# A change to a kernel

A Trainium2 kernel in Tile for eight cores. Each change is traced through the code before it is run; then its result is given, and at the end why.

## The inputs

From the reference program:

~~~python
kernel_name = 'mk_adaln_d1_jaxref_r8_8e0eb6'
~~~

The reference program's inputs, by name, type and shape, before any split over the cores:

~~~text
L0_attn_x: bfloat16 [8, 512, 128]
L0_attn_Wq: bfloat16 [128, 128]
L0_attn_bq: bfloat16 [128]
L0_attn_Wk: bfloat16 [128, 128]
L0_attn_bk: bfloat16 [128]
L0_attn_Wv: bfloat16 [128, 128]
L0_attn_bv: bfloat16 [128]
L0_attn_Wo: bfloat16 [128, 128]
L0_attn_bo: bfloat16 [128]
L0_attn_Wpk: bfloat16 [128, 128]
L0_attn_bpk: bfloat16 [128]
L0_attn_Wpq: bfloat16 [128, 128]
L0_attn_bpq: bfloat16 [128]
L0_attn_rel_emb: bfloat16 [128, 128]
L0_ffn_gate_w: bfloat16 [8, 128]
L0_ffn_expert_gate: bfloat16 [8, 352, 128]
L0_ffn_expert_up: bfloat16 [8, 352, 128]
L0_ffn_expert_down: bfloat16 [8, 128, 352]
L0_ffn_shared_gate: bfloat16 [352, 128]
L0_ffn_shared_up: bfloat16 [352, 128]
L0_ffn_shared_down: bfloat16 [128, 352]
L0_c: bfloat16 [8, 128]
L0_wmod: bfloat16 [128, 768]
~~~

## The kernel

This version passes the check below.

~~~python
import math
import numpy as np
import ml_dtypes
import concourse.bass as bass
import concourse.tile as tile
from concourse import mybir
from concourse.kernels.custom_comms.mesh import tile_mesh_allgather_device
BF = mybir.dt.bfloat16
F32 = mybir.dt.float32
AF = mybir.ActivationFunctionType
ALU = mybir.AluOpType
S = 1.0 / math.sqrt(24.0)
EPS = 1e-5
CORES = ("core_a", "core_b", "hbm")
G8 = [list(range(8))]
def input_shard_spec():
    return {"L0_attn_x": (CORES, None, None), "L0_c": (CORES, None)}
def _consts():
    p = np.arange(128)
    c = np.zeros((128, NC16), np.float32)
    c[:, 0:128] = np.eye(128)
    for w_ in range(2):
        z = c[:, 128 + 256 * w_:384 + 256 * w_].reshape(128, 16, 16)
        z[p, p // 8, p % 8] = 1.0
    c[:, 640:656] = (p[:, None] // 8 == np.arange(16)[None, :])
    f = c[:, 656:]
    f[:, 0:16] = (15 - p[:, None] // 8 == np.arange(16)[None, :])
    for j in range(2):
        for v in range(3):
            rows = p % 16 < 8
            if v < 2:
                rows = rows | (p % 16 == 8 + 2 * v) | (p % 16 == 9 + 2 * v)
            f[:, 16 + 3 * j + v] = ((p // 16) % 2 == j) & rows
    f[:, 22] = ((p % 16 == 8) | (p % 16 == 10))
    f[:, 23] = ((p % 16 == 9) | (p % 16 == 11))
    f[:, 24] = -0.5
    f[:, 25] = np.where(p < 32, 1.0, 0.0)
    f[:, 26] = np.where(p < 32, 0.0, 1.0)
    f[:, 32:40] = np.arange(8)[None, :]
    for r in range(128):
        f[32 * (r // 32) + 8, 40 + r] = 1.0
    return c.astype(ml_dtypes.bfloat16)
NC16 = 656 + 168
FAR = [(0, 192, 448, 0, 0), (2, 448, 512, 0, 0), (1, 320, 512, 0, 0), (2, 0, 192, 64, 1), (1, 0, 64, 192, 1), (3, 64, 320, 0, 1)]
BAND = [(0, 448, 512, 0, 0), (2, 192, 448, 0, 2), (0, 0, 192, 64, 2), (3, 320, 512, 0, 2), (1, 64, 320, 0, 2), (3, 0, 64, 192, 1)]
E = 384
def kernel(tc, ins, outs):
    nc = tc.nc
    out = outs[0]
    V, A, PE, GP, SP = nc.vector, nc.scalar, nc.tensor, nc.gpsimd, nc.sync
    c16d = nc.inline_tensor(_consts(), name="c16d")
    with tc.sbuf_pool(name="sb", bufs=1) as sb, tc.sbuf_pool(name="wk", bufs=3) as wk, \
            tc.psum_pool(name="pss", bufs=3) as pss, tc.psum_pool(name="psw", bufs=2) as psw, \
            tc.tile_pool(name="dr", bufs=1, space=bass.MemoryType.DRAM) as drp, tc.manual_schedule():
        def S2():
            return pss.tile([128, 2, 512], F32, tag="s", name="s")
        def W(dt=F32):
            return psw.tile([128, 512], dt, tag="w", name="w")
        def bias(i, n, eng):
            eng.dma_start(out=brow[:, i, :], in_=ins["L0_attn_" + n].rearrange("(o d) -> o d", o=1))
        nat = {n: sb.tile([128, 128], BF, name="nat" + n) for n in ("Wpk", "Wpq", "rel_emb", "Wq", "Wk", "Wv", "Wo")}
        def ldw(n, eng):
            eng.dma_start(out=nat[n][:], in_=ins["L0_attn_" + n][:, :])
        xt = sb.tile([128, 4, 128], BF, name="xt")
        brow = sb.tile([1, 6, 128], BF, name="brow")
        c16 = sb.tile([128, NC16], BF, name="c16")
        ccol = sb.tile([128, 1], BF, name="ccol")
        wmod = sb.tile([128, 768], BF, name="wmod")
        gwn = sb.tile([8, 128], BF, name="gwn")
        SP.dma_start(out=xt[:], in_=ins["L0_attn_x"][0].rearrange("(p t) d -> p t d", t=4))
        A.dma_start(out=c16[:], in_=c16d[:, :])
        ldw("rel_emb", SP)
        A.dma_start(out=ccol[:], in_=ins["L0_c"][:, :].rearrange("o k -> k o"))
        ldw("Wpk", SP)
        A.dma_start(out=wmod[:], in_=ins["L0_wmod"][:, :])
        ldw("Wpq", SP)
        ldw("Wq", SP)
        ldw("Wk", SP)
        ldw("Wv", SP)
        ldw("Wo", SP)
        bias(4, "bv", SP)
        bias(5, "bo", SP)
        SP.dma_start(out=gwn[:], in_=ins["L0_ffn_gate_w"][:, :])
        bias(2, "bpk", GP)
        bias(3, "bpq", GP)
        bias(0, "bq", GP)
        bias(1, "bk", GP)
        ident = c16[:, 0:128]
        ones = sb.tile([1, 512], BF, name="ones")
        wrm = sb.tile([128, 512], BF, name="wrm")
        V.memset(wrm[:], 0.0)
        V.memset(ones[:], 1.0)
        def warm(n):
            pw = W()
            for i in range(n):
                PE.matmul(pw[:], wrm[:, 0:128], wrm[:], start=True, stop=True)
        warm(10)
        cf = sb.tile([128, 40], F32, name="cf")
        V.tensor_copy(cf[:], c16[:, 656:696])
        sm = cf[:, 0:16]
        V.tensor_scalar(cf[:, 25:26], cf[:, 25:26], S, cf[:, 26:27], op0=ALU.mult, op1=ALU.add)
        fmask = cf[:, 16:22]
        mva = sb.tile([128, 4, 2], F32, name="mva")
        mvb = sb.tile([128, 4, 2], F32, name="mvb")
        bst = sb.tile([128, 8, 6], F32, name="bst")
        rsa = sb.tile([128, 4], F32, name="rsa")
        rsb = sb.tile([128, 4], F32, name="rsb")
        def rstd(mv, rs):
            V.tensor_scalar(rs[:], mv[:, :, 1], EPS, None, op0=ALU.add)
            GP.tensor_tensor(rs[:], rs[:], cf[:, 24:25].to_broadcast([128, 4]), op=ALU.pow)
        for t in range(4):
            V.bn_stats(bst[:, t, :], xt[:, t, :])
        for t in range(4):
            V.bn_aggr(mva[:, t, :], bst[:, t, :])
        rstd(mva, rsa)
        th = sb.tile([128, 1], F32, name="th")
        sc = sb.tile([128, 1], F32, name="sc")
        scb = sb.tile([128, 128], BF, name="scb")
        A.activation(th[:], ccol[:], AF.Tanh, scale=0.5)
        V.tensor_scalar(th[:], th[:], 1.0, 0.5, op0=ALU.add, op1=ALU.mult)
        V.tensor_tensor(sc[:], th[:], ccol[:], op=ALU.mult)
        V.tensor_copy(scb[:], sc[:, 0:1].to_broadcast([128, 128]))
        def tr(srcs):
            ps = W(BF)
            for i, s_ in enumerate(srcs):
                PE.transpose(ps[:, i * 128:(i + 1) * 128], s_, ident)
            return ps
        p1 = tr([nat["rel_emb"][:], nat["Wpk"][:], nat["Wpq"][:]])
        wpT = sb.tile([128, 3, 128], BF, name="wpT")
        A.copy(wpT[:], p1[:, 0:384].rearrange("p (a c) -> p a c", a=3))
        relT = wpT[:, 0, :]
        relR = sb.tile([128, 128], BF, name="relR")
        V.tensor_copy(relR[:, 0:1], p1[:, 127:128])
        V.tensor_copy(relR[:, 1:128], p1[:, 0:128][:, 126::-1])
        pm = W()
        for i in range(4):
            PE.matmul(pm[:, i:i + 1], brow[:, i, :], ones[:, 0:1], start=True, stop=True)
        for j, blk in enumerate((0, 1, 3, 4)):
            PE.matmul(pm[:, 4 + j:5 + j], wmod[:, blk * 128:(blk + 1) * 128], scb[:, 0:1], start=True, stop=True)
        warm(1)
        bmf = sb.tile([128, 10], F32, name="bmf")
        bcol = sb.tile([128, 2], BF, name="bcol")
        V.tensor_copy(bmf[:, 0:8], pm[:, 0:8])
        mcol = bmf[:, 4:8]
        ends = sb.tile([128, 4], F32, name="ends")
        ext = sb.tile([128, 2, E], BF, name="ext")
        dre = drp.tile([2, 128 * E], BF, name="dre")
        RT = [sb.tile([128, 16, E], BF, name=f"RT{w_}") for w_ in range(2)]
        RK, RQ = RT
        pt = S2()
        for w_ in range(2):
            PE.matmul(pt[:, w_, 0:128], wpT[:, 1 + w_, :], relT if w_ == 0 else relR[:], start=True, stop=True)
        pgt = [S2(), S2()]
        for b in range(4):
            for w_ in range(2):
                PE.matmul(pgt[b // 2][32 * w_:32 * w_ + 32, b % 2, :], ones[:, 0:32], brow[:, w_, :].unsqueeze(1).to_broadcast([1, 4, 128]),
                          start=True, stop=False, skip_group_check=True)
        V.tensor_scalar(bmf[:, 8:9], bmf[:, 3:4], S, None, op0=ALU.mult)
        for w_ in range(2):
            ps = pt[:, w_, 0:128]
            mul = (1.0, S)[w_]
            bc = bmf[:, 2 + w_:3 + w_]
            V.tensor_scalar(ends[:, 2 * w_:2 * w_ + 2], ps[:, 0:128:127] if w_ == 0 else ps[:, 127::-127], bc, mul, op0=ALU.add, op1=ALU.mult)
            V.tensor_tensor(c16[:, 128 + 256 * w_:384 + 256 * w_].rearrange("p (h e) -> p h e", e=16)[:, :, 9 - w_:12 - w_:2],
                            c16[:, 640:656].unsqueeze(2).to_broadcast([128, 16, 2]),
                            ends[:, 2 * w_:2 * w_ + 2].unsqueeze(1).to_broadcast([128, 16, 2]), op=ALU.mult)
        V.tensor_copy(bcol[:], bmf[:, 0:2])
        V.tensor_scalar(bmf[:, 5:8:2], bmf[:, 5:8:2], 1.0, None, op0=ALU.add)
        Zq, Zk = c16[:, 128:384], c16[:, 384:640]
        pz = W()
        PE.matmul(pz[:, 0:256], nat["Wq"][:], Zq, start=True, stop=True)
        PE.matmul(pz[:, 256:512], nat["Wk"][:], Zk, start=True, stop=True)
        pad = sb.tile([128, 2, 16, 16], BF, name="pad")
        A.copy(pad[:], pz[:].rearrange("p (w h e) -> p w h e", w=2, h=16))
        pcol = W()
        for w_ in range(2):
            for X in range(2):
                PE.matmul(pcol[:, 2 * w_ + X:2 * w_ + X + 1], (Zq, Zk)[w_][:, X * 128:X * 128 + 128], bcol[:, w_:w_ + 1], start=True, stop=True)
        col = sb.tile([128, 4], F32, name="col")
        xn = sb.tile([128, 4, 128], BF, name="xn")
        for t in range(4):
            V.tensor_scalar(xn[:, t, :], xt[:, t, :], mva[:, t, 0:1], rsa[:, t:t + 1], op0=ALU.subtract, op1=ALU.mult)
        ph = tr([xn[:, t, :] for t in range(4)])
        hT = sb.tile([128, 512], BF, name="hT")
        V.tensor_scalar(hT[:].rearrange("c (p t) -> c t p", t=4), ph[:].rearrange("c (t p) -> c t p", t=4),
                        mcol[:, 1:2], mcol[:, 0:1], op0=ALU.mult, op1=ALU.add)
        V.tensor_scalar(col[:, 0:2], pcol[:, 0:2], S, cf[:, 22:23], op0=ALU.mult, op1=ALU.add)
        V.tensor_scalar(col[:, 2:4], pcol[:, 2:4], cf[:, 23:24], None, op0=ALU.add)
        for w_ in range(2):
            ps = pt[:, w_, 0:128]
            lo, hi = (0, 1) if w_ == 0 else (3, 2)
            A.activation(ext[:, w_, 0:128], ends[:, lo:lo + 1].to_broadcast([128, 128]), AF.Copy)
            A.activation(ext[:, w_, 256:384], ends[:, hi:hi + 1].to_broadcast([128, 128]), AF.Copy)
            A.activation(ext[:, w_, 128:256], ps, AF.Identity, scale=(1.0, S)[w_], bias=bmf[:, (2, 8)[w_]:(3, 9)[w_]])
            SP.dma_start(out=dre[w_].rearrange("(d h c) -> h d c", d=8, h=16), in_=ext[:, w_, :])
        gp_ = sb.tile([128, 16, 16, 8], BF, tag="gp", name="gp_")[0:64]
        for b in range(16):
            for w_ in range(2):
                PE.matmul(pgt[b // 8][32 * w_:32 * w_ + 32, b // 4 % 2, b % 4 * 128:b % 4 * 128 + 128], hT[:, b:512:16], pad[:, w_, :, 0:8],
                          start=False, stop=True, skip_group_check=True)
        for b4 in range(4):
            o_ = gp_[:, :, 12 - 4 * b4:16 - 4 * b4, :][:, :, ::-1, :]
            i_ = pgt[b4 // 2][0:64, b4 % 2, :].rearrange("a (b h d) -> a h b d", b=4, h=16)
            if b4 // 2:
                A.activation(o_, i_, AF.Copy, scale=cf[0:64, 25:26])
            else:
                V.tensor_scalar(o_, i_, cf[0:64, 25:26], None, op0=ALU.mult)
        def table_read(w_, X):
            src = dre[w_]
            n = 8 * E if X == 0 else 8 * E - 16
            SP.dma_start(out=RT[w_][:].rearrange("p h x -> p (h x)")[:, X * 8 * E:X * 8 * E + n],
                         in_=bass.AP(src.tensor, src.offset + (1 - w_) + X * 8 * E, [[1, 16], [16 * E, 8], [1, n]]))
        for X in range(2):
            for w_ in range(2):
                table_read(w_, X)
        qx = [sb.tile([128, 512], BF, name=f"q{X}") for X in range(2)]
        kx = [sb.tile([128, 512], BF, name=f"k{X}") for X in range(2)]
        kv = [sb.tile([128, 6, 512], BF, name=f"kv{X}") for X in range(2)]
        pqk = [None, None]
        def proj(X):
            pqk[X] = (W(), W())
            for w_ in range(2):
                PE.matmul(pqk[X][w_][:], pad[:, w_, X * 8:X * 8 + 8, :].rearrange("p h c -> p (h c)"), hT[:], start=True, stop=True)
        proj(0)
        A.activation(qx[0][:], pqk[0][0][:], AF.Identity, scale=S, bias=col[:, 0:1])
        V.tensor_scalar(kx[0][:], pqk[0][1][:], col[:, 2:3], None, op0=ALU.add)
        for jv in (0, 1, 3, 4):
            V.tensor_scalar(kv[0][:, jv, :], kx[0][:], fmask[:, jv:jv + 1], None, op0=ALU.mult)
        MK = sb.tile([128, 48, 256], BF, tag="MK", name="MK")
        vaug = sb.tile([128, 4, 16, 32], BF, name="vaug")
        for z in range(4):
            GP.memset(MK[:, 16 + 4 * z:20 + 4 * z, :].rearrange("p s x -> p (s x)").bitcast(F32), 0.0)
        GP.memset(vaug[:].bitcast(F32), 0.0)
        GP.memset(vaug[:, :, :, 8:9], 1.0)
        P = sb.tile([128, 16, 1024], BF, tag="P", name="P")
        pbt = {}
        def qk(ps, X, i, pieces, last):
            g, j = i // 2, i % 2
            for ip, (kt, q0, q1, col_, v) in enumerate(pieces):
                c0 = (kt % 2) * 256 + col_
                yield lambda ip=ip, kt=kt, q0=q0, q1=q1, c0=c0, v=v: PE.matmul(
                    ps[:, kt // 2, c0:c0 + q1 - q0], kv[X][32 * g:32 * g + 32, 3 * j + v, kt * 128:kt * 128 + 128],
                    qx[X][32 * g:32 * g + 32, q0:q1], start=(ip < 2), stop=last, skip_group_check=True)
        def zipped(*gens):
            for fs in zip(*gens):
                for f in fs:
                    f()
        def exp_far(ps, X, i):
            A.activation(P[:, X * 8 + i, :], ps[:].rearrange("p b x -> p (b x)"), AF.Exp)
        def pos(ps, X, i):
            h = X * 8 + i
            if (X, i // 4) not in pbt:
                pbt[X, i // 4] = wk.tile([128, 4, 1024], BF, tag="pb", name="pb", bufs=2)
            for B in range(2):
                for jj in range(16):
                    kts = [k for k in (2 * B, 2 * B + 1) if 0 <= 8 * k - 4 + jj < 32]
                    a0 = 8 * kts[0] - 4 + jj
                    o_ = ps[:, B, :].rearrange("p (k w) -> p k w", k=2)[:, kts[0] - 2 * B:kts[-1] + 1 - 2 * B, 16 * jj:16 * jj + 16]
                    r_ = MQ[:, :, h * 32 + a0:h * 32 + a0 + 8 * (len(kts) - 1) + 1:8].rearrange("p b k -> p k b")
                    PE.matmul(o_, RK[:, h, 240 - 16 * jj:368 - 16 * jj], r_, start=False, stop=False, skip_group_check=True)
            for kt in range(4):
                w0, w1 = (64 if kt == 0 else 0), (192 if kt == 3 else 256)
                for s in range(2):
                    for c in range(4):
                        x0 = 112 - 32 * c - 16 * s
                        PE.matmul(ps[32 * c:32 * c + 32, kt // 2, (kt % 2) * 256 + w0:(kt % 2) * 256 + w1],
                                  MK[:, 16 * s:16 * s + 32, h * 16 + 4 * kt + c], RQ[:, h, x0 + w0:x0 + w1],
                                  start=False, stop=True, skip_group_check=True)
            A.activation(pbt[X, i // 4][:, i % 4, :], ps[:].rearrange("p b x -> p (b x)"), AF.Exp)
        def far2(X, i, i2):
            pa, pb = S2(), S2()
            zipped(qk(pa, X, i, FAR, True), qk(pb, X, i2, FAR, True))
            exp_far(pa, X, i)
            exp_far(pb, X, i2)
        def band_far(X, i, X2, i2):
            pa, pb = S2(), S2()
            zipped(qk(pa, X, i, BAND, False), qk(pb, X2, i2, FAR, True))
            exp_far(pb, X2, i2)
            pos(pa, X, i)
        def band2(X, i, i2):
            pa, pb = S2(), S2()
            zipped(qk(pa, X, i, BAND, False), qk(pb, X, i2, BAND, False))
            pos(pa, X, i)
            pos(pb, X, i2)
        C = sb.tile([128, 2, 512], BF, name="C")
        MQ = sb.tile([128, 16, 512], BF, tag="MQ", name="MQ")
        for w_ in range(2):
            pc_ = W(BF)
            for h in range(16):
                PE.transpose(pc_[:, h * 32:h * 32 + 32], gp_[32 * w_:32 * w_ + 32, h].rearrange("a b d -> a (b d)"),
                             ident[32 * w_:32 * w_ + 32, 32 * w_:32 * w_ + 32])
            if w_ == 0:
                V.tensor_copy(C[:, 0, :], pc_[:])
            else:
                V.tensor_copy(C[:, 1, :].rearrange("p (s x) -> p x s", s=2), pc_[:].rearrange("p (x s) -> p x s", s=2))
        p2 = tr([nat["Wv"][:]])
        wvT = sb.tile([128, 128], BF, name="wvT")
        V.tensor_copy(wvT[:], p2[:, 0:128])
        far2(0, 0, 2)
        def exp_q(X, b):
            V.tensor_scalar(MQ[:, b, X * 256:X * 256 + 256], C[:, 0, X * 256:X * 256 + 256], sm[:, b:b + 1], None, op0=ALU.mult)
        def exp_k(X, b, eng):
            o_, i_ = MK[:, b:b + 33:32, X * 128:X * 128 + 128], C[:, 1, :].rearrange("p (s x) -> p s x", s=2)[:, :, X * 128:X * 128 + 128]
            if eng is A:
                A.mul(o_, i_, sm[:, b:b + 1])
            else:
                eng.tensor_scalar(o_, i_, sm[:, b:b + 1], None, op0=ALU.mult)
        for b in range(16):
            exp_q(0, b)
        pv_ = W()
        PE.matmul(pv_[:], ones[:, 0:128], brow[:, 4, :].unsqueeze(1).to_broadcast([1, 4, 128]), start=True, stop=False, skip_group_check=True)
        for t in range(4):
            PE.matmul(pv_[:, t * 128:(t + 1) * 128], hT[:, t * 128:(t + 1) * 128], wvT[:], start=False, stop=True, skip_group_check=True)
        for b in range(6):
            exp_k(0, b, A)
        for jv in (2, 5):
            V.tensor_scalar(kv[0][:, jv, :], kx[0][:], fmask[:, jv:jv + 1], None, op0=ALU.mult)
        for b in range(6, 16):
            exp_k(0, b, V)
        V.tensor_copy(vaug[:, :, :, 0:8], pv_[:].rearrange("p (t h d) -> p t h d", t=4, d=8))
        proj(1)
        A.activation(qx[1][:], pqk[1][0][:], AF.Identity, scale=S, bias=col[:, 1:2])
        A.activation(kx[1][:], pqk[1][1][:], AF.Identity, bias=col[:, 3:4])
        for jv in (0, 1, 3, 4):
            V.tensor_scalar(kv[1][:, jv, :], kx[1][:], fmask[:, jv:jv + 1], None, op0=ALU.mult)
        for jv in (2, 5):
            V.tensor_scalar(kv[1][:, jv, :], kx[1][:], fmask[:, jv:jv + 1], None, op0=ALU.mult)
        for b in range(16):
            exp_q(1, b)
        for b in range(16):
            exp_k(1, b, V)
        wgT = sb.tile([128, 9 * 352], BF, name="wgT")
        wuT = sb.tile([128, 9 * 352], BF, name="wuT")
        wdT = sb.tile([128, 3, 9 * 128], BF, name="wdT")
        for dst, en, sn in ((wgT, "expert_gate", "shared_gate"), (wuT, "expert_up", "shared_up")):
            SP.dma_start_transpose(out=dst[:, 0:2816], in_=ins["L0_ffn_" + en].rearrange("e h d -> (e h) d"))
            SP.dma_start_transpose(out=dst[:, 2816:3168], in_=ins["L0_ffn_" + sn][:, :])
        for c, c0 in enumerate((0, 128, 224)):
            SP.dma_start_transpose(out=wdT[:, c, 0:1024], in_=ins["L0_ffn_expert_down"].rearrange("e d h -> (e d) h")[:, c0:c0 + 128])
            SP.dma_start_transpose(out=wdT[:, c, 1024:1152], in_=ins["L0_ffn_shared_down"][:, c0:c0 + 128])
        gab = sb.tile([128, 256], F32, name="gab")
        gsg = sb.tile([128, 256], F32, name="gsg")
        xg = sb.tile([128, 4, 128], F32, name="xg")
        woG = sb.tile([128, 128], BF, name="woG")
        gwT = sb.tile([128, 8], F32, name="gwT")
        idf = sb.tile([128, 128], F32, name="idf")
        def late_setup():
            pg = W()
            PE.matmul(pg[:, 0:128], scb[:], wmod[:, 256:384], start=True, stop=True)
            PE.matmul(pg[:, 128:256], scb[:], wmod[:, 640:768], start=True, stop=True)
            PE.matmul(pg[:, 256:384], ones[:, 0:128], brow[:, 5, :], start=True, stop=True)
            V.tensor_copy(gab[:], pg[:, 0:256])
            V.tensor_scalar(gsg[:], gab[:], 0.0, 2.0, op0=ALU.is_ge, op1=ALU.mult)
            V.tensor_scalar(gsg[:], gsg[:], -1.0, None, op0=ALU.add)
            V.scalar_tensor_tensor(gab[:], gab[:], -1.0, gab[:], op0=ALU.mult, op1=ALU.max)
            V.scalar_tensor_tensor(gab[:], gab[:], 0.25, gsg[:], op0=ALU.max, op1=ALU.mult)
            V.tensor_tensor(gsg[:, 0:128], gab[:, 0:128], pg[:, 256:384], op=ALU.mult)
            GP.tensor_tensor(xg[:], xt[:], gsg[:, 0:128].unsqueeze(1).to_broadcast([128, 4, 128]), op=ALU.add)
            pw_ = tr([nat["Wo"][:]])
            V.tensor_tensor(woG[:], pw_[:, 0:128], gab[:, 0:128], op=ALU.mult)
            GP.tensor_copy(idf[:], ident)
            GP.memset(wdT[0:32, 2, :], 0.0)
            pgw = W(BF)
            PE.transpose(pgw[:, 0:8], gwn[:], ident[0:8, 0:8])
            V.tensor_copy(gwT[:], pgw[:, 0:8])
        ctx = sb.tile([128, 4, 128], BF, name="ctx")
        def pv(X, gq):
            po = W()
            n = 0
            for src, pieces in ((None, FAR), (pbt[X, gq], BAND)):
                for (kt, q0, q1, col_, v) in pieces:
                    for c in range(4):
                        h = X * 8 + gq * 4 + c
                        c0 = kt * 256 + col_
                        PE.matmul(po[32 * c:32 * c + 32, q0:q1], vaug[:, kt, h, :], (P[:, h, c0:c0 + q1 - q0] if src is None else src[:, c, c0:c0 + q1 - q0]),
                                  start=(n == 0), stop=(n == 11), skip_group_check=True)
                    n += 1
            cu = wk.tile([128, 512], BF, tag="cu", name="cu")
            V.tensor_copy(cu[:], po[:])
            return cu
        def pv_fin(X, gq, cu):
            pt_ = tr([cu[:, t * 128:(t + 1) * 128] for t in range(4)])
            ptv = pt_[:].rearrange("p (t c e) -> p t c e", t=4, c=4)
            rc = wk.tile([128, 4, 4], F32, tag="rc", name="rc")
            V.reciprocal(rc[:], ptv[:, :, :, 8])
            h = X * 8 + gq * 4
            V.tensor_tensor(ctx[:, :, h * 8:h * 8 + 32].rearrange("p t (c d) -> p t c d", c=4), ptv[:, :, :, 0:8],
                            rc[:].unsqueeze(3).to_broadcast([128, 4, 4, 8]), op=ALU.mult)
        mates = [(0, 3), (0, 5), (0, 1), (0, 4), (0, 7), (0, 6), (1, 0), (1, 1), (1, 2), (1, 3), (1, 4), (1, 5), (1, 6), (1, 7)]
        cus = {}
        for n, mate in enumerate(mates):
            band_far(n // 8, n % 8, *mate)
            if n == 2:
                late_setup()
            if n in (4, 8, 12):
                cus[n] = pv((n - 4) // 8, (n - 4) // 4 % 2)
            if n in (5, 9, 13):
                pv_fin((n - 5) // 8, (n - 5) // 4 % 2, cus[n - 1])
        band2(1, 6, 7)
        c3_ = pv(1, 1)
        dm = sb.tile([128, 1], BF, name="dm")
        A.activation(dm[:], pbt[1, 1][:, 3, 1023:1024], AF.Silu)
        warm(2)
        pv_fin(1, 1, c3_)
        warm(2)
        pc = tr([ctx[:, t, :] for t in range(4)])
        ctxT = sb.tile([128, 512], BF, name="ctxT")
        V.tensor_copy(ctxT[:], pc[:])
        po = S2()
        x2 = sb.tile([128, 4, 128], F32, name="x2")
        xh = sb.tile([128, 2, 512], F32, tag="gp", name="xh")
        xn2 = xh[:, 0].rearrange("p (t d) -> p t d", t=4)
        for t in range(4):
            PE.matmul(po[:, t // 2, (t % 2) * 128:(t % 2) * 128 + 128], ctxT[:, t:512:4], woG[:], start=True, stop=True)
        warm(6)
        for t in range(4):
            V.tensor_tensor(x2[:, t, :], po[:, t // 2, (t % 2) * 128:(t % 2) * 128 + 128], xg[:, t, :], op=ALU.add)
            V.bn_stats(bst[:, 4 + t, :], x2[:, t, :])
        for t in range(4):
            V.bn_aggr(mvb[:, t, :], bst[:, 4 + t, :])
        rstd(mvb, rsb)
        warm(8)
        for t in range(4):
            V.tensor_scalar(xn2[:, t, :], x2[:, t, :], mvb[:, t, 0:1], rsb[:, t:t + 1], op0=ALU.subtract, op1=ALU.mult)
        ph2 = W()
        for t in range(4):
            PE.transpose(ph2[:, t * 128:(t + 1) * 128], xn2[:, t, :], idf[:])
        h2f = xh[:, 1]
        h2 = sb.tile([128, 512], BF, name="h2")
        A.activation(h2[:], ph2[:], AF.Identity, scale=mcol[:, 3:4], bias=mcol[:, 2:3])
        V.tensor_scalar(h2f, ph2[:], mcol[:, 3:4], mcol[:, 2:3], op0=ALU.mult, op1=ALU.add)
        acc = W()
        chunks = [(e, c, c0) for e in (8, 0, 1, 2, 3, 4, 5, 6, 7) for c, c0 in enumerate((0, 128, 224))]
        FF = sb.tile([128, 8, 2, 512], BF, tag="MQ", name="FF")
        XE = sb.tile([128, 8, 512], BF, tag="MK", name="XE")
        CB = sb.tile([128, 3, 512], BF, name="CB")
        comb = sb.tile([128, 4, 8], BF, name="comb")
        units = [chunks[i:i + 2] for i in range(0, 27, 2)]
        Hs = {}
        def router():
            pl = W()
            for t in range(4):
                PE.matmul(pl[:, t * 8:t * 8 + 8], h2f[:, t * 128:(t + 1) * 128], gwT[:], start=True, stop=True)
            lg = sb.tile([128, 4, 8], F32, name="lg")
            srt = sb.tile([128, 4, 8], F32, name="srt")
            idx = sb.tile([128, 4, 8], mybir.dt.uint32, name="idx")
            fi = sb.tile([128, 4, 2], F32, name="fi")
            wt = sb.tile([128, 4, 2], F32, name="wt")
            df = sb.tile([128, 4], F32, name="df")
            oh = sb.tile([128, 2, 4, 8], F32, name="oh")
            V.tensor_copy(lg[:], pl[:, 0:32].rearrange("p (t e) -> p t e", e=8))
            for t in range(4):
                V.max(srt[:, t, :], lg[:, t, :])
            V.tensor_tensor(df[:], srt[:, :, 1], srt[:, :, 0], op=ALU.subtract)
            A.activation(df[:], df[:], AF.Tanh, scale=0.5)
            for t in range(4):
                V.max_index(idx[:, t, :], srt[:, t, :], lg[:, t, :])
            V.tensor_copy(fi[:], idx[:, :, 0:2])
            for k in range(2):
                V.tensor_tensor(oh[:, k], cf[:, 32:40].unsqueeze(1).to_broadcast([128, 4, 8]), fi[:, :, k:k + 1].to_broadcast([128, 4, 8]), op=ALU.is_equal)
            V.tensor_scalar(wt[:, :, 0], df[:], -0.5, 0.5, op0=ALU.mult, op1=ALU.add)
            V.tensor_scalar(wt[:, :, 1], df[:], 0.5, 0.5, op0=ALU.mult, op1=ALU.add)
            V.scalar_tensor_tensor(df[:], wt[:, :, 0], 1e-20, wt[:, :, 1], op0=ALU.add, op1=ALU.add)
            V.reciprocal(df[:], df[:])
            V.tensor_tensor(wt[:], wt[:], df[:].unsqueeze(2).to_broadcast([128, 4, 2]), op=ALU.mult)
            for k in range(2):
                V.tensor_tensor(oh[:, k], oh[:, k], wt[:, :, k:k + 1].to_broadcast([128, 4, 8]), op=ALU.mult)
            V.tensor_tensor(comb[:], oh[:, 0], oh[:, 1], op=ALU.add)
        def make_xe(e):
            pe_ = W()
            for t in range(4):
                PE.matmul(pe_[:, t * 128:(t + 1) * 128], comb[:, t, e:e + 1].to_broadcast([128, 128]), ident, start=True, stop=True)
            A.copy(CB[:, e % 3, :], pe_[:])
            if e > 0:
                GP.tensor_tensor(XE[:, e, :], h2[:], CB[:, e % 3, :], op=ALU.mult)
        def gate_up(u):
            n = len(units[u])
            pg_, pu_ = S2(), S2()
            for i, (e, c, c0) in enumerate(units[u]):
                PE.matmul(pg_[:, i, :], wgT[:, e * 352 + c0:e * 352 + c0 + 128], h2[:], start=True, stop=True)
            for i, (e, c, c0) in enumerate(units[u]):
                PE.matmul(pu_[:, i, :], wuT[:, e * 352 + c0:e * 352 + c0 + 128], h2[:] if e in (0, 8) else XE[:, e, :], start=True, stop=True)
            ga_ = FF[:, u % 3]
            A.activation(ga_[:, 0:n, :], pg_[:, 0:n, :], AF.Silu)
            Hs[u] = FF[:, 3 + u % 5]
            if u == 0:
                router()
            V.tensor_tensor(Hs[u][:, 0:n, :], ga_[:, 0:n, :], pu_[:, 0:n, :], op=ALU.mult)
        def scale0(u):
            for i, (e, c, c0) in enumerate(units[u]):
                if e == 0:
                    GP.tensor_tensor(Hs[u][:, i, :], Hs[u][:, i, :], CB[:, 0, :], op=ALU.mult)
        nd = [0]
        def down(u):
            for i, (e, c, c0) in enumerate(units[u]):
                for t in range(4):
                    PE.matmul(acc[:, t * 128:(t + 1) * 128], Hs[u][:, i, t * 128:(t + 1) * 128], wdT[:, c, e * 128:(e + 1) * 128],
                              start=(nd[0] == 0), stop=(nd[0] >= 104), skip_group_check=True)
                    nd[0] += 1
        gate_up(0)
        gate_up(1)
        down(0)
        gate_up(2)
        warm(3)
        make_xe(1)
        make_xe(0)
        make_xe(2)
        gate_up(3)
        scale0(1)
        scale0(2)
        make_xe(3)
        gate_up(4)
        down(3)
        gate_up(5)
        down(1)
        make_xe(4)
        down(4)
        gate_up(6)
        down(2)
        down(5)
        make_xe(5)
        for u in range(7, 14):
            gate_up(u)
            if u in (8, 10):
                make_xe(u // 2 + 2)
            down(u - 1)
        down(13)
        res = sb.tile([128, 4, 128], BF, name="res")
        rf = sb.tile([128, 4, 128], F32, name="rf")
        V.tensor_tensor(rf[:], acc[:].rearrange("p (t d) -> p t d", t=4), gab[:, 128:256].unsqueeze(1).to_broadcast([128, 4, 128]), op=ALU.mult)
        V.tensor_tensor(res[:], rf[:], x2[:], op=ALU.add)
        every = sb.tile([128, 8, 512], BF, tag="P", name="every")
        tile_mesh_allgather_device(tc, every[:], res[:].rearrange("p t d -> p (t d)"), "R p f -> S p R f", replica_groups=G8)
        SP.dma_start(out=out.rearrange("b (p t) d -> p b (t d)", t=4), in_=every[:])
~~~

## The check

Each version is built for the chip and then run in the instruction-level simulator with its race detector on. The run must end, and the outputs must be finite and agree with the reference within bounds. A version can fail by a data race, a semaphore race, a deadlock, NaN or inf, wrong values, a read of memory that it has not written, or a refusal by the build. The simulator fills memory that was never written with NaN and refuses most reads of bytes that still belong to an earlier tile. Tile gives a tile its slot at its first write; tiles of one tag take their slots in the order in which the code first writes them, while other ready work may be reordered; a deadlock over slots is found when the kernel is built.

## Change 1, to the kernel above

~~~diff
--- before.py
+++ after.py
@@ -27,15 +27,16 @@
     f[:, 0:16] = (15 - p[:, None] // 8 == np.arange(16)[None, :])
     for j in range(2):
         for v in range(3):
-            rows = p % 16 < 8
+            rows = (p % 16 < 8) | (p % 16 == 12)
             if v < 2:
                 rows = rows | (p % 16 == 8 + 2 * v) | (p % 16 == 9 + 2 * v)
             f[:, 16 + 3 * j + v] = ((p // 16) % 2 == j) & rows
     f[:, 22] = ((p % 16 == 8) | (p % 16 == 10))
-    f[:, 23] = ((p % 16 == 9) | (p % 16 == 11))
+    f[:, 23] = ((p % 16 == 9) | (p % 16 == 11) | (p % 16 == 12))
     f[:, 24] = -0.5
     f[:, 25] = np.where(p < 32, 1.0, 0.0)
     f[:, 26] = np.where(p < 32, 0.0, 1.0)
+    f[:, 27] = 0.5
     f[:, 32:40] = np.arange(8)[None, :]
     for r in range(128):
         f[32 * (r // 32) + 8, 40 + r] = 1.0
@@ -50,10 +51,16 @@
     V, A, PE, GP, SP = nc.vector, nc.scalar, nc.tensor, nc.gpsimd, nc.sync
     c16d = nc.inline_tensor(_consts(), name="c16d")
     with tc.sbuf_pool(name="sb", bufs=1) as sb, tc.sbuf_pool(name="wk", bufs=3) as wk, \
-            tc.psum_pool(name="pss", bufs=3) as pss, tc.psum_pool(name="psw", bufs=2) as psw, \
+            tc.psum_pool(name="pss", bufs=2) as pss, tc.psum_pool(name="psf", bufs=1) as psf, tc.psum_pool(name="psw", bufs=2) as psw, \
             tc.tile_pool(name="dr", bufs=1, space=bass.MemoryType.DRAM) as drp, tc.manual_schedule():
         def S2():
             return pss.tile([128, 2, 512], F32, tag="s", name="s")
+        def F2():
+            return psf.tile([128, 2, 512], F32, tag="f", name="f")
+        rot = [0]
+        def R2():
+            rot[0] += 1
+            return F2() if rot[0] % 3 == 0 else S2()
         def W(dt=F32):
             return psw.tile([128, 512], dt, tag="w", name="w")
         def bias(i, n, eng):
@@ -147,7 +154,7 @@
         dre = drp.tile([2, 128 * E], BF, name="dre")
         RT = [sb.tile([128, 16, E], BF, name=f"RT{w_}") for w_ in range(2)]
         RK, RQ = RT
-        pt = S2()
+        pt = F2()
         for w_ in range(2):
             PE.matmul(pt[:, w_, 0:128], wpT[:, 1 + w_, :], relT if w_ == 0 else relR[:], start=True, stop=True)
         pgt = [S2(), S2()]
@@ -249,8 +256,6 @@
             A.activation(P[:, X * 8 + i, :], ps[:].rearrange("p b x -> p (b x)"), AF.Exp)
         def pos(ps, X, i):
             h = X * 8 + i
-            if (X, i // 4) not in pbt:
-                pbt[X, i // 4] = wk.tile([128, 4, 1024], BF, tag="pb", name="pb", bufs=2)
             for B in range(2):
                 for jj in range(16):
                     kts = [k for k in (2 * B, 2 * B + 1) if 0 <= 8 * k - 4 + jj < 32]
@@ -266,22 +271,28 @@
                         PE.matmul(ps[32 * c:32 * c + 32, kt // 2, (kt % 2) * 256 + w0:(kt % 2) * 256 + w1],
                                   MK[:, 16 * s:16 * s + 32, h * 16 + 4 * kt + c], RQ[:, h, x0 + w0:x0 + w1],
                                   start=False, stop=True, skip_group_check=True)
+        def exp_band(ps, X, i):
+            if (X, i // 4) not in pbt:
+                pbt[X, i // 4] = wk.tile([128, 4, 1024], BF, tag="pb", name="pb", bufs=2)
             A.activation(pbt[X, i // 4][:, i % 4, :], ps[:].rearrange("p b x -> p (b x)"), AF.Exp)
         def far2(X, i, i2):
-            pa, pb = S2(), S2()
+            pa, pb = F2(), S2()
             zipped(qk(pa, X, i, FAR, True), qk(pb, X, i2, FAR, True))
             exp_far(pa, X, i)
             exp_far(pb, X, i2)
         def band_far(X, i, X2, i2):
-            pa, pb = S2(), S2()
+            pb, pa = F2(), S2()
             zipped(qk(pa, X, i, BAND, False), qk(pb, X2, i2, FAR, True))
             exp_far(pb, X2, i2)
             pos(pa, X, i)
+            exp_band(pa, X, i)
         def band2(X, i, i2):
             pa, pb = S2(), S2()
             zipped(qk(pa, X, i, BAND, False), qk(pb, X, i2, BAND, False))
             pos(pa, X, i)
+            exp_band(pa, X, i)
             pos(pb, X, i2)
+            exp_band(pb, X, i2)
         C = sb.tile([128, 2, 512], BF, name="C")
         MQ = sb.tile([128, 16, 512], BF, tag="MQ", name="MQ")
         for w_ in range(2):
@@ -358,13 +369,42 @@
             GP.tensor_tensor(xg[:], xt[:], gsg[:, 0:128].unsqueeze(1).to_broadcast([128, 4, 128]), op=ALU.add)
             pw_ = tr([nat["Wo"][:]])
             V.tensor_tensor(woG[:], pw_[:, 0:128], gab[:, 0:128], op=ALU.mult)
-            GP.tensor_copy(idf[:], ident)
             GP.memset(wdT[0:32, 2, :], 0.0)
             pgw = W(BF)
             PE.transpose(pgw[:, 0:8], gwn[:], ident[0:8, 0:8])
             V.tensor_copy(gwT[:], pgw[:, 0:8])
+        flag = sb.tile([1, 1], mybir.dt.int32, name="flag")
+        sq = sb.tile([128, 16, 16, 8], BF, name="sq")
+        sqe = sb.tile([128, 2, 128], BF, name="sqe")
+        n2 = sb.tile([64, 256], F32, name="n2")
+        n1 = sb.tile([64, 16], F32, name="n1")
+        nm = sb.tile([16, 4], F32, name="nm")
+        bt = sb.tile([16, 4], F32, name="bt")
+        bm = sb.tile([1, 2], F32, name="bm")
+        def bound1():
+            GP.tensor_tensor(sq[0:64], gp_, gp_, op=ALU.mult)
+            V.tensor_tensor(sqe[:], ext[:, :, 128:256], ext[:, :, 128:256], op=ALU.mult)
+        def bound2():
+            V.tensor_reduce(n2[:], sq[0:64].rearrange("a h b d -> a (h b) d"), axis=mybir.AxisListType.X, op=ALU.add)
+            V.tensor_reduce(n1[:], n2[:].rearrange("a (h b) -> a h b", h=16), axis=mybir.AxisListType.X, op=ALU.max)
+        def bound3():
+            pn = W()
+            PE.transpose(pn[0:16, 0:64], n1[:], idf[0:64, 0:64])
+            PE.matmul(pn[0:16, 128:384], c16[:, 640:656], sqe[:].rearrange("p w r -> p (w r)"), start=True, stop=True)
+            V.tensor_reduce(nm[:, 0:2], pn[0:16, 0:64].rearrange("h (w a) -> h w a", w=2), axis=mybir.AxisListType.X, op=ALU.max)
+            V.tensor_reduce(nm[:, 2:4], pn[0:16, 128:384].rearrange("h (w r) -> h w r", w=2), axis=mybir.AxisListType.X, op=ALU.max)
+            V.tensor_tensor(bt[:, 0:2], nm[:, 1:3], nm[:, 0:1].to_broadcast([16, 2]), op=ALU.mult)
+            V.tensor_tensor(bt[:, 2:3], nm[:, 1:2], nm[:, 3:4], op=ALU.mult)
+            V.tensor_scalar(bt[:, 0:3], bt[:, 0:3], 1.02, 1e-12, op0=ALU.mult, op1=ALU.add)
+            GP.tensor_tensor(bt[:, 0:3], bt[:, 0:3], cf[0:16, 27:28].to_broadcast([16, 3]), op=ALU.pow)
+            V.tensor_reduce(bt[:, 3:4], bt[:, 0:3], axis=mybir.AxisListType.X, op=ALU.add)
+        def bound4():
+            pn = W()
+            PE.transpose(pn[0:1, 0:16], bt[:, 3:4], idf[0:16, 0:16])
+            V.tensor_reduce(bm[:, 0:1], pn[0:1, 0:16], axis=mybir.AxisListType.X, op=ALU.max)
+            V.tensor_scalar(flag[:], bm[:, 0:1], 75.0, None, op0=ALU.is_gt)
         ctx = sb.tile([128, 4, 128], BF, name="ctx")
-        def pv(X, gq):
+        def pv(X, gq, cu=None):
             po = W()
             n = 0
             for src, pieces in ((None, FAR), (pbt[X, gq], BAND)):
@@ -375,7 +415,8 @@
                         PE.matmul(po[32 * c:32 * c + 32, q0:q1], vaug[:, kt, h, :], (P[:, h, c0:c0 + q1 - q0] if src is None else src[:, c, c0:c0 + q1 - q0]),
                                   start=(n == 0), stop=(n == 11), skip_group_check=True)
                     n += 1
-            cu = wk.tile([128, 512], BF, tag="cu", name="cu")
+            if cu is None:
+                cu = wk.tile([128, 512], BF, tag="cu", name="cu")
             V.tensor_copy(cu[:], po[:])
             return cu
         def pv_fin(X, gq, cu):
@@ -386,27 +427,79 @@
             h = X * 8 + gq * 4
             V.tensor_tensor(ctx[:, :, h * 8:h * 8 + 32].rearrange("p t (c d) -> p t c d", c=4), ptv[:, :, :, 0:8],
                             rc[:].unsqueeze(3).to_broadcast([128, 4, 4, 8]), op=ALU.mult)
+        def exact_softmax(cu_last):
+            mx = P[:, 0:2, :].rearrange("p a x -> p (a x)").bitcast(F32).rearrange("p (X b i e) -> p X b i e", X=2, b=4, i=8)
+            stage = P[:, 4:8, :].rearrange("p a x -> p (a x)").bitcast(F32).rearrange("p (n b x) -> p n b x", n=2, b=2)
+            V.memset(mx, 0.0)
+            V.memset(mx[:, :, :, :, 12:13], -3.0e38)
+            for X in range(2):
+                for i in range(8):
+                    for k, (pieces, off) in enumerate(((FAR, 1), (BAND, 3))):
+                        ps = S2()
+                        for f in qk(ps, X, i, pieces, k == 0):
+                            f()
+                        if k:
+                            pos(ps, X, i)
+                        V.tensor_copy(stage[:, k], ps[:])
+                        for B in range(2):
+                            pt_ = W()
+                            for n in range(4):
+                                PE.transpose(pt_[:, n * 128:n * 128 + 128], stage[:, k, B, n * 128:n * 128 + 128], idf[:])
+                            tm = wk.tile([128, 4], F32, tag="tm", name="tm", bufs=2)
+                            V.tensor_reduce(tm[:], pt_[:].rearrange("p (n x) -> p n x", n=4), axis=mybir.AxisListType.X, op=ALU.max)
+                            for n in range(4):
+                                b_ = (2 * B + n // 2 + n % 2 + off) % 4
+                                V.tensor_tensor(mx[:, X, b_, i, 12:13], mx[:, X, b_, i, 12:13], tm[:, n:n + 1], op=ALU.max)
+            V.tensor_scalar(mx, mx, -1.0, None, op0=ALU.mult)
+            for X in range(2):
+                pt_ = W()
+                for b_ in range(4):
+                    PE.transpose(pt_[:, b_ * 128:b_ * 128 + 128], mx[:, X, b_].rearrange("p i e -> p (i e)"), idf[:])
+                V.tensor_tensor(qx[X][:, 64:512], qx[X][:, 64:512], pt_[:, 0:448], op=ALU.add)
+                V.tensor_tensor(qx[X][:, 0:64], qx[X][:, 0:64], pt_[:, 448:512], op=ALU.add)
+            pbt.clear()
+            for X in range(2):
+                for gq in range(2):
+                    for j in range(2):
+                        far2(X, 4 * gq + j, 4 * gq + 2 + j)
+                    for j in range(2):
+                        band2(X, 4 * gq + j, 4 * gq + 2 + j)
+                    if (X, gq) == (1, 1):
+                        pv(1, 1, cu_last)
+                    else:
+                        pv_fin(X, gq, pv(X, gq))
         mates = [(0, 3), (0, 5), (0, 1), (0, 4), (0, 7), (0, 6), (1, 0), (1, 1), (1, 2), (1, 3), (1, 4), (1, 5), (1, 6), (1, 7)]
         cus = {}
         for n, mate in enumerate(mates):
             band_far(n // 8, n % 8, *mate)
             if n == 2:
+                GP.tensor_copy(idf[:], ident)
+                bound1()
+            if n == 6:
                 late_setup()
+                bound2()
+            if n == 7:
+                bound3()
+            if n == 10:
+                bound4()
             if n in (4, 8, 12):
                 cus[n] = pv((n - 4) // 8, (n - 4) // 4 % 2)
             if n in (5, 9, 13):
                 pv_fin((n - 5) // 8, (n - 5) // 4 % 2, cus[n - 1])
         band2(1, 6, 7)
         c3_ = pv(1, 1)
+        over = nc.values_load(flag[0:1, 0:1], min_val=0, max_val=1)
+        with tc.If(over == 1):
+            exact_softmax(c3_)
         dm = sb.tile([128, 1], BF, name="dm")
-        A.activation(dm[:], pbt[1, 1][:, 3, 1023:1024], AF.Silu)
+        A.activation(dm[:], xt[:, 0, 0:1], AF.Silu)
         warm(2)
         pv_fin(1, 1, c3_)
         warm(2)
         pc = tr([ctx[:, t, :] for t in range(4)])
         ctxT = sb.tile([128, 512], BF, name="ctxT")
         V.tensor_copy(ctxT[:], pc[:])
-        po = S2()
+        po = F2()
         x2 = sb.tile([128, 4, 128], F32, name="x2")
         xh = sb.tile([128, 2, 512], F32, tag="gp", name="xh")
         xn2 = xh[:, 0].rearrange("p (t d) -> p t d", t=4)
@@ -475,7 +568,7 @@
                 GP.tensor_tensor(XE[:, e, :], h2[:], CB[:, e % 3, :], op=ALU.mult)
         def gate_up(u):
             n = len(units[u])
-            pg_, pu_ = S2(), S2()
+            pg_, pu_ = R2(), R2()
             for i, (e, c, c0) in enumerate(units[u]):
                 PE.matmul(pg_[:, i, :], wgT[:, e * 352 + c0:e * 352 + c0 + 128], h2[:], start=True, stop=True)
             for i, (e, c, c0) in enumerate(units[u]):
~~~

### Trace

1. Hunks in order.
- `_consts`: row 12 of each 16-row head group enters the six masks and `f[:, 23]`; new column 27 = 0.5.
- Pools: `pss` goes from 3 to 2 slots; new `psf` has 1 slot (tag "f"). `R2` rotates between them.
- `pt` moves to `F2`.
- `pos` loses its `pbt` allocation and exp, which become `exp_band`.
- `far2` and `band_far` take one F and one S tile.
- `late_setup` loses the `idf` copy.
- New `flag`, `sq`, `sqe`, `n2`, `n1`, `nm`, `bt`, `bm`, and `bound1` to `bound4`.
- `pv` takes an optional `cu`; new `exact_softmax`.
- Main loop: `idf` and `bound1` at n=2, `late_setup` and `bound2` at 6, `bound3` at 7, `bound4` at 10.
- `values_load` and `tc.If`; `dm` now reads `xt`.
- The later `po` becomes F; `gate_up` uses `R2`.

2. Does row 12 alter the ordinary scores? `pad` takes its columns from Z. Z has ones at columns 0 to 7, and the strided writes `9 - w_:12 - w_:2` reach 9 and 11 for w=0, 8 and 10 for w=1. Column 12 is zero in both. Projected row 12 is therefore 0. `qx` adds `pcol*S + cf[:, 22]`, which is 0 there. `kx` adds `cf[:, 23]`, now 1. The masked `kv` row 12 is 1, and the product with `qx` is 0. Scores are unchanged.

3. Is column 27 present in `cf`? `cf` copies `c16[:, 656:696]`, 40 columns, and `f` begins at 656. Column 27 is included; 0.5 is exact in bf16.

4. PSUM: an S tile is 2×512×4 = 4096 B, two banks. Two S, one F and two W make 4+2+2 = 8 banks, exactly all of them.

5. Do slots cycle? At first `pt` holds F, and the two `pgt` tiles hold both S slots. `pt` ends with the `ext` activations and `pgt` with the `gp_` scalings; both are issued before `far2(0, 0, 2)`, and none needs a new S or F tile. In `band_far` n=0, `pa` takes S and `pb` takes F. F waits for the `exp_far(pa...)` of `far2`, which needs only matmuls already issued. At n=1, F waits for n=0's `exp_far(pb)`, placed on ScalarE ahead of n=0's `exp_band`. S at n=2 waits for `exp_band` of n=0. `band2` takes both S slots, after the exps of n=12 and n=13. Every wait points to earlier work.

6. `gate_up` rotation: u=0 takes S,S; u=1 F,S; u=2 S,F; u=3 S,S. F at u=1 follows the `po` reads that form `x2`. S at u=1 waits for the u=0 `Silu`, and S at u=2 for the u=0 product. These are the same distances as a three-slot ring. `acc` holds one W from `down(0)` on, and the other serves `warm` and `make_xe`, unaltered.

7. `pb` tag, two slots: tiles (0,0), (0,1), (1,0), (1,1) are first written at n=0, 4, 8, 12. (1,0) needs `pv(0,0)`, issued at n=4 after `band_far` 4; (1,1) needs `pv(0,1)` at n=8. Both precede the need.

8. Who writes `idf` before its readers? `GP.tensor_copy(idf[:], ident)` is at n=2; `bound3` reads at n=7, `bound4` at n=10 and `ph2` later. `late_setup` at n=6 still precedes `woG`, `xg` and `gwT` uses in the tail.

9. `bound1` reads `gp_[0:64]`, all written by the four b4 passes: 4 blocks of 4 cover b=0..15. `xh` shares tag "gp", but its first write is in the tail, after `bound1`. `ext[:, :, 128:256]` has been written for both w. GpSimd touches SBUF only, so the Trainium skill's ban on PSUM for that engine is kept.

10. `bound2`: `sq` [64,256,8] reduces to `n2` [64,256] in fp32, then to `n1` [64,16]. `bound3`: transpose of [64,16] gives [16,64] with a 64×64 identity. The matmul, K=128 and M=16, gives 256 columns in 128:384. Its `start=True` hits the same bank as the transpose. Does that spoil columns 0:64? The Trainium skill's PSUM page says such a start clears the written bits and leaves unwritten bytes' data. Nothing accumulates afterwards, so the reduction reads good data. `nm` columns 0..3 are all written before the products; `bt[:, 0:3]` is full before pow and `bt[:, 3:4]` before the transpose. Pow bases are sums of squares plus 1e-12, hence positive.

11. `bound4`: [16,1] becomes [1,16]; `bm[:, 0:1]` is written then read, and `bm[:, 1:2]` never read. `flag` is a 0/1 int32, within the load's stated range. It is written before `values_load` under the same tile name, so dependency tracking has an edge. How the load is lowered is not shown.

12. SBUF additions: `sq` 4096, `sqe` 512, `n2` 1024, `n1` 64, `flag`/`nm`/`bt`/`bm` 32 each, `tm` two of 32: about 5.9 KB. The large printed holders (`P` 32768, `RT` 24576, `MK` 24576, `MQ` 16384, `pb` 16384, the weights 19584, `kv` 12288) and the rest come to about 204,000 B, against about 212,992. About 9 KB remains, beyond 5 KiB. Scratch of the allgather helper is not printed.

13. The If body must build even if not taken. `mx`: two rows of `P`, 4096 B, are 1024 fp32 = 2×4×8×16. `stage`: 8192 B are 2048 fp32 = 2×2×512. They use rows 0:2 and 4:8, disjoint. `P`'s old readers, the `pv` calls, all come earlier in code.

14. Block index: FAR kt=0 starts at q=192, b_=1 by `off` 1; kt=1, n=1 covers 448..512 and 0..64, b_=3. BAND kt=0, n=0 covers the same wrap, b_=3 by `off` 3; n=1 is 64..192, b_=0. The additions to `qx` use `[:, 64:512]` with 0:448 and `[:, 0:64]` with 448:512, consistent. The transposed rows are i*16+e, so minus the maximum falls on row 12, where `kv` is 1. Other rows add zero.

15. `cu`, three slots: `cus[4]`, `cus[8]`, `cus[12]`, then `c3_`, then three more in the If while `c3_` stays live until `pv_fin(1, 1, c3_)`. Would a strict ring give the third new tile `c3_`'s slot, and so a cycle? In strict rotation the sequence is 0,1,2,0,1,2,0, which would stick. Slots here come from a pool of free ones at first write. When the third is written, the other two slots have been freed by their `pv_fin` reads, so one is available.

16. Other tiles in the If: `pbt.clear()` forces fresh `pb` tiles, whose old slots are released since `dm` no longer reads `pbt`. `far2` uses F,S and `band2` S,S, as in step 5. `pv(1, 1, cu_last)` overwrites an existing tile; on the untaken path `c3_` keeps its first value. No tile first written inside is read outside. `qx` and `P` are not needed afterwards except `P`'s slot by `every`.

17. Weighing: the riskiest access is the register load of `flag` and the conditional around shared tiles. It closes on `V.tensor_scalar(flag[:], ...)` preceding the load, and on `pv(1, 1, cu_last)` writing into an already written tile. Remaining doubt lies in how the builder handles an If under manual scheduling, including `cu` in step 15. The forecast is a pass, with a build-time slot deadlock as the runner-up.

Verdict before the run: it passes the check (chance of passing: 72 in 100).

### Result

The version passed the check.

## Why change 1 passed

A near version read memory that it had not written, or went out of bounds:

~~~text
concourse.bass_interp.WorkerFailure: Worker process crashed during simulation: 2 (exit code 1), 3 (exit code 1), 4 (exit code 1), 5 (exit code 1), 6 (exit code 1), 7 (exit code 1), 8 (exit code 1)
Worker 2 raised RuntimeError: Attempt to read data for sbuf tensor pb_5301 (id: 157) accessed memory that's potentially conflicting with
- pb_1699 (line 276, id: 80)
(The other workers' errors are in this exception's `raised`, and on stderr.)
~~~

From that version to this one:

~~~diff
--- before.py
+++ after.py
@@ -493,5 +493,5 @@
             exact_softmax(c3_)
         dm = sb.tile([128, 1], BF, name="dm")
-        A.activation(dm[:], pbt[1, 1][:, 3, 1023:1024], AF.Silu)
+        A.activation(dm[:], xt[:, 0, 0:1], AF.Silu)
         warm(2)
         pv_fin(1, 1, c3_)
~~~

The fragile place is the join after `with tc.If(over == 1):`. Python traces `exact_softmax(c3_)` whether or not the chip takes the arm. There `pbt.clear()` empties the dictionary, and `exp_band` fills it with new `pb` tiles whose writes exist only inside the arm. After the join, `pbt[1, 1]` therefore names an arm tile.

The near version still had `A.activation(dm[:], pbt[1, 1][:, 3, 1023:1024], AF.Silu)`. Its message refuses a read of `pb_5301` because the bytes conflict with `pb_1699`. Only the `dm` operand differs from the passing version, so `pb_5301` is the tile that `pbt[1, 1]` names there, the arm's (1, 1) tile. `pb_1699`, with the lower id, is an earlier tile of the tag. Had the arm run, its own writes would have filled these bytes; with the arm skipped, the slot still held the earlier tile's data. The printed diff between the two versions changes only this operand.

The passing line reads `xt[:, 0, 0:1]`, loaded unconditionally at the start. Two tiles that the arm rewrites are read after the join. `pv(1, 1, cu_last)` rewrites `c3_`, already written by `c3_ = pv(1, 1)`, and the arm's `pv_fin` calls rewrite parts of `ctx` that the main loop wrote at n=5, 9 and 13. Both paths leave these bytes written. The deciding rule is the check's: most reads of bytes that still belong to an earlier tile are refused, and the near version's `dm` read was one of these. In the kernel before the change no arm existed, so `pbt[1, 1]` named the tile written at n=12 to 13 and in `band2(1, 6, 7)`.

The trace in hindsight. The forecast was right. Step 16 decided it with "No tile first written inside is read outside".

Step 16 is false in "whose old slots are released since `dm` no longer reads `pbt`": after `pbt.clear()` the near version's `dm` read a new arm tile, so it never held the old ones.

Step 14 is false in "kt=1, n=1": the code's n=1 is kt=0 and gives b_=2; kt=1's second half is n=3, b_=(0+1+1+1)%4=3.

Step 10 is false in "Pow bases are sums of squares plus 1e-12": each base is 1.02 times a product of two maxima of such sums, plus 1e-12, which is still positive.

Step 17 ranks the `flag` load as riskiest and omits the `dm` read.

Step 15 rested on an assumed slot choice, and step 11 on an unprinted lowering; the pass settles that both build. The near message implies a skipped arm, at least on worker 2, so the arm's arithmetic is likely not run.

To carry over. When a runtime-conditional arm rebinds a Python dictionary of tiles, check every lookup after the join: it must name a tile written on the path that skips the arm too.
